# A change to a kernel

A Trainium2 kernel in raw Bass. Each change is traced through the code before it is run; then its result is given, and at the end why.

## The inputs

From the reference program:

~~~python
kernel_name = 'mk_sandwich_d2_jaxref_r8_1e046e'
~~~

The reference program's inputs, by name, type and shape:

~~~text
L0_attn_x: float32 [2, 512, 256]
L0_attn_wq: float32 [256, 256]
L0_attn_wk: float32 [64, 256]
L0_attn_wv: float32 [64, 256]
L0_attn_wo: float32 [256, 256]
L0_ffn_W1: float32 [1024, 256]
L0_ffn_W2: float32 [256, 1024]
L0_ffn_W3: float32 [1024, 256]
L1_attn_Wk: float32 [256, 256]
L1_attn_bk: float32 [256]
L1_attn_Wv: float32 [256, 256]
L1_attn_bv: float32 [256]
L1_attn_Wr: float32 [256, 256]
L1_attn_br: float32 [256]
L1_attn_Wo: float32 [256, 256]
L1_attn_bo: float32 [256]
L1_attn_tmk: float32 [256]
L1_attn_tmv: float32 [256]
L1_attn_tmr: float32 [256]
L1_attn_u: float32 [256]
L1_attn_w: float32 [256]
L1_ffn_gate_w: float32 [256, 32]
L1_ffn_wg: float32 [32, 256, 96]
L1_ffn_wu: float32 [32, 256, 96]
L1_ffn_wd: float32 [32, 96, 256]
L1_ffn_sg: float32 [256, 704]
L1_ffn_su: float32 [256, 704]
L1_ffn_sd: float32 [704, 256]
L1_ffn_seg: float32 [256, 1]
~~~

## The kernel

This version passes the check below. Parts that the changes do not touch are left out, as marked.

~~~python
from contextlib import ExitStack, contextmanager
import numpy as np
import concourse.bass as bass
from concourse import mybir
F32 = mybir.dt.float32
F32R = mybir.dt.float32r
BF16 = mybir.dt.bfloat16
U32 = mybir.dt.uint32
ALU = mybir.AluOpType
ACT = mybir.ActivationFunctionType
AX = mybir.AxisListType
P = 128
D = 256
DC = D // P
B, T = 2, 512
N = B * T
TILES = N // P
TPB = T // P
NKV, GQ, HD = 8, 4, 8
NG = B * NKV
HID = 1024
HC = HID // P
# ... lines 23 to 31 left out
class Chain:
    def __init__(self, eng, sem):
        self.eng, self.sem, self.n, self.off = eng, sem, 0, 0
    def step(self, ins):
        ins.then_inc(self.sem, 1)
        self.n += 1
        return ins
# ... lines 39 to 42 left out
        before = self.n
# ... lines 44 to 48 left out
def need(eng, sem, value):
    if not isinstance(value, int) or value > 0:
        eng.wait_ge(sem, value)
def sandwich_kernel(nc, x, consts, wq, wk, wv, wo, w1, w3, w2, mix_w, vecs, bo, route_w, moe_w,
                    select, out):
    ctx = ExitStack()
    with ctx:
        def sem(name):
            return ctx.enter_context(nc.semaphore(name))
        at = [(nc.sbuf_base + 31) // 32 * 32]
        SIZE = {F32: 4, F32R: 4, BF16: 2, U32: 4}
        def sb(name, shape, dt):
            size = int(np.prod(shape[1:])) * SIZE[dt]
            t = nc.alloc_sbuf_tensor_at(name, shape, dt, offset=at[0])
            at[0] += (size + 31) // 32 * 32
            assert at[0] <= nc.sbuf_usable_end, (name, at[0])
            return t
        xa = sb("xa", [P, TILES, D], F32)
        xb = sb("xb", [P, TILES, D], F32)
        ident = sb("ident", [P, P], F32)
        identb = sb("identb", [P, P], BF16)
        had = sb("had", [P, P], F32)
        hadr = sb("hadr", [P, P], F32R)
        ones = sb("ones", [P, P], F32)
        zero = sb("zero", [P, 1, 1], F32)
        waited = sb("waited", [P, 3], F32)
        hide_cols = sb("hide_cols", [P, P], BF16)
        halfneg = sb("halfneg", [P, TILES], F32)
        st6 = sb("st6", [P, TILES, 6], F32)
        mv = sb("mv", [P, TILES, 2], F32)
        ve = sb("ve", [P, TILES], F32)
        rstd = sb("rstd", [P, TILES], F32)
        nmr = sb("nmr", [P, TILES], F32)
        nmrz = sb("nmrz", [P, TILES], F32)
        asum = sb("asum", [P, 4], F32)
        wsc = sb("wsc", [P, 4], F32)
        qsc = sb("qsc", [P, 1], F32)
        wsg_at = at[0]
        wsg = sb("wsg", [P, 4, DC * D], F32R)
        w2hi = sb("w2hi", [P, HC, D], F32R)
        w2lo = sb("w2lo", [P, HC, D], F32R)
        att_at = at[0]
        att = sb("att", [P, NG * TPB * 32], F32)
        vec = sb("vec", [P, 8, DC], F32)
        omt = sb("omt", [P, 3, DC], F32)
        ubk = sb("ubk", [P, DC], F32)
        ubw = sb("ubw", [P, DC], F32)
        nwd = sb("nwd", [P, DC], F32)
        so2 = sb("so2", [P, 1], F32)
        def place(start, *wanted):
            at[0] = start
            made = [sb(*w) for w in wanted]
            return made, at[0]
        region = at[0]
        (q_all, k_all, v_all), stage = place(
            region, ("q_all", [P, NG * GQ * T], BF16), ("k_all", [P, NG * T], BF16),
            ("v_all", [P, NG * TPB * 32], F32))
        (probs, v_now, o_cols), end = place(
            stage, ("probs", [P, 2, 10, T], F32), ("v_now", [P, 2, TPB, 32], F32),
            ("o_cols", [P, 2, T], F32))
        (kparts1,), _ = place(end - 2 * T * 4, ("kparts1", [64, 3, T], BF16))
        (negm, negr, m3, mrow, rsum), region_end = place(
            end, ("negm", [P, 2, TPB, GQ], F32), ("negr", [P, 2, TPB, GQ], F32),
            ("m3", [P, 2, TPB, 3, GQ], BF16), ("mrow", [3 * GQ, 2, T], BF16),
            ("rsum", [P, 2, TPB, GQ], F32))
        (xn0, cols0_hi, cols0_lo, w2b, wraw, qf), end = place(
            stage, ("xn0", [P, TPB, D], F32), ("cols0_hi", [P, DC, N], F32R),
            ("cols0_lo", [P, DC, N], F32R), ("w2b", [P, HC, D], F32),
            ("wraw", [P, 4, DC * D], F32), ("qf", [P, DC, T], F32))
        assert end <= region_end
        (qparts0, kf, kparts0, w2a), _ = place(
            region_end, ("qparts0", [P, 3, DC, T], BF16), ("kf", [64, T], F32),
            ("kparts0", [64, 3, T], BF16), ("w2a", [P, HC, D], F32))
        (qparts1,), _ = place(att_at, ("qparts1", [P, 3, DC, T], BF16))
        qparts, kparts = (qparts0, qparts1), (kparts0, kparts1)
        (w1hi, w3hi, w1lo, w3lo), half_q = place(
            region, ("w1hi", [P, DC, HID], F32R), ("w3hi", [P, DC, HID], F32R),
            ("w1lo", [P, DC, HID], F32R), ("w3lo", [P, DC, HID], F32R))
        (w1raw, w3raw), _ = place(half_q - 2 * DC * HID * 4, ("w1raw", [P, DC, HID], F32),
                                  ("w3raw", [P, DC, HID], F32))
        (cols_hi, cols_lo, rows, rwhi, rwlo, sg, hf, select_sb), end = place(
            half_q, ("cols_hi", [P, DC, N], F32R), ("cols_lo", [P, DC, N], F32R),
            ("rows", [P, TILES, D], F32), ("rwhi", [P, 4, DC, D], F32R),
            ("rwlo", [P, 4, DC, D], F32R), ("sg", [P, 2, T], F32), ("hf", [P, 2, T], F32),
            ("select_sb", [P, MC * P], BF16))
        assert end <= stage
        (rwraw,), _ = place(half_q + 4 * DC * N * 4, ("rwraw", [P, 4, DC, D], F32))
        (h_hi, h_lo), end = place(stage, ("h_hi", [P, 2, T], F32R), ("h_lo", [P, 2, T], F32R))
        mixing = end
        (xT, mix, mixed, m_hi, m_lo, ct, iota), end = place(
# ... lines 139 to 142 left out
        (gate_hi, gate_lo, bo_sb), end = place(
            end, ("gate_hi", [P, DC, RW], F32R), ("gate_lo", [P, DC, RW], F32R),
            ("bo_sb", [P, D], F32))
        (logits, top8, topi, topf, wtop, wsum, comb, eq, cb), end = place(
            end, ("logits", [P, TILES, RW], F32), ("top8", [P, TILES, 8], F32),
            ("topi", [P, TILES, 8], U32), ("topf", [P, TILES, 8], F32),
# ... lines 149 to 151 left out
        (gate_raw, logits_t), end = place(end, ("gate_raw", [P, DC, RW], F32),
                                          ("logits_t", [RW, T], F32))
        (decay, gain), _ = place(mixing, ("decay", [P, DC, T], F32), ("gain", [P, DC, T], F32))
        (num, den), _ = place(mixing + DC * (T + 8 + T) * 4, ("num", [P, DC, T], F32),
                              ("den", [P, DC, T], F32))
        (mraw,), _ = place(wsg_at, ("mraw", [P, PLACES, 3 * D], F32))
        (mslot_hi, mslot_lo), end = place(region, ("mslot_hi", [P, PLACES, 3 * D], F32R),
                                          ("mslot_lo", [P, PLACES, 3 * D], F32R))
        assert end <= half_q
        ps = ctx.enter_context(nc.psum_tensor("ps", [P, 8, 512], F32))
        q_dram = nc.dram_tensor("q_parts_scratch", (3, D, N), BF16).ap()
        k_dram = nc.dram_tensor("k_parts_scratch", (3, 3 * NKV * HD, N), BF16).ap()
        x_rows = x.rearrange("(t p) d -> p t d", p=P)
        out_rows = out.rearrange("(t p) d -> p t d", p=P)
        s_x = [sem("x0_loaded"), sem("x1_loaded")]
        s_const = sem("consts_loaded")
        s_constb = sem("bf16_consts_loaded")
        s_w = sem("attn_weights_loaded")
        s_dve = sem("vector_order")
        s_pool = sem("pool_order")
        s_ready = sem("pool_constants_ready")
        ln_var = sem("ln_variance_ready")
        ln_rstd = sem("ln_rstd_ready")
        ln_rows = sem("ln_rows_ready")
        tr_done = sem("rows_transposed")
        hi_done = sem("cols_hi_ready")
        lo_done = sem("cols_lo_ready")
        s_abs = sem("weight_abs_sums_ready")
        s_tot = sem("weight_totals_ready")
        s_sign = sem("weight_signs_ready")
        s_scale = sem("weight_scales_ready")
        q_mm = sem("q_product_done")
# ... lines 184 to 193 left out
        s1_full = sem("score_rows_full")
        s1_read = sem("score_rows_read")
# ... lines 196 to 252 left out
        wkv_lo = sem("wkv_lo_ready")
        z_biased = sem("z_biased")
        logit_cols = sem("routing_logits_as_columns")
        logit_copied = sem("routing_logits_copied")
        route_mm = sem("routing_logits_as_rows")
        route_ex = sem("routing_exponent_ready")
        route_exp = sem("routing_exp_done")
        route_rows = sem("routing_rows_ready")
        route_t = sem("routing_transposed")
        route_cols = sem("routing_cols_ready")
        m_loaded = [sem(f"expert_chunk_loaded_{i}") for i in range(PLACES)]
        m_hi_ready = sem("expert_hi_ready")
        m_lo_ready = sem("expert_lo_ready")
# ... lines 266 to 273 stand in the diff
        SLOTS = NG + 4
        MT_AT, MROW_AT, OT_AT, DIV_AT, PV_AT, OC_AT = 3, 4, 1, 3, 7, 9
        FIRST, PAIRS = 4, 4
        def slots(eng, body, per=None):
            for n in range(FIRST):
                body(n, n % 2, n // 2)
            with (eng.Fori(0, PAIRS) if per is None else eng.loop(PAIRS, per)) as i:
                body(i * 2 + FIRST, 0, i + FIRST // 2)
                body(i * 2 + (FIRST + 1), 1, i + FIRST // 2)
            for n in range(FIRST + 2 * PAIRS, SLOTS):
                body(n, n % 2, n // 2)
        def has(n, lag):
            return not isinstance(n, int) or 0 <= n - lag < NG
# ... lines 287 to 298 left out
            return ps[:, z_bank(part, b) + t // 2, (t % 2) * D:(t % 2 + 1) * D]
        block = ctx.enter_context(nc.Block())
        @block.sync
        def _(sp):
            for b in range(B):
                sp.dma_start(xa[:, b * TPB:(b + 1) * TPB, :],
                             x_rows[:, b * TPB:(b + 1) * TPB, :]).then_inc(s_x[b], 16)
                if b == 0:
                    sp.dma_start(ident[:], consts[:, 0:P]).then_inc(s_const, 16)
            for n, w in enumerate((wq, wk, wv, wo)):
                cols = w.shape[1]
                sp.dma_start(wraw[:, n, 0:DC * cols],
                             w.rearrange("(k p) o -> p k o", p=P)).then_inc(s_w, 16)
            sp.dma_start(w2a[:, :, :], w2.rearrange("(c p) d -> p c d", p=P)).then_inc(s_w2, 16)
            sp.dma_start(had[:, :], consts[:, 2 * P:3 * P]).then_inc(s_w2, 16)
            sp.dma_start(vec[:, :, :], vecs).then_inc(s_vec, 16)
            def spill(b):
                sp.wait_ge(k_split, b + 1)
                for i in range(3):
                    rows_i = slice(i * NKV * HD, (i + 1) * NKV * HD)
                    sp.dma_start(
                        k_dram[:, rows_i, b * T:(b + 1) * T].rearrange("j r t -> r j t"),
                        kparts[b][:, :, :]).then_inc(k_spilled, 16)
                sp.wait_ge(q_split, DC * (b + 1))
                for i in range(3):
                    sp.dma_start(
                        q_dram[i, :, b * T:(b + 1) * T].rearrange("(m p) t -> p m t", p=P),
                        qparts[b][:, i, :, :]).then_inc(q_spilled, 16)
            def load_k(b):
                sp.wait_ge(k_spilled, 48 * (b + 1))
                if b == 0:
                    sp.wait_ge(s_ready, 3)
                for j in range(3):
                    sp.dma_start(
                        k_all[24 * j:24 * j + 24, b * NKV * T:(b + 1) * NKV * T]
# ... lines 334 to 336 left out
            def load_q(g, par, turn):
                need(sp, q_in[par], turn * 48)
                for j in range(3):
                    sp.dma_start(
                        q_all[24 * j:24 * j + 24, bass.ds(g * (GQ * T), GQ * T)]
                        .rearrange("r (h t) -> r h t", h=GQ),
                        q_dram[:, :, bass.ds(g // NKV * T, T)]
                        .rearrange("i (d h) t -> (i d) h t", d=HD)
                        [:, bass.ds(g % NKV * GQ, GQ), :]).then_inc(q_in[par], 16)
            spill(0)
            load_k(0)
            sp.wait_ge(q_spilled, 48)
            load_q(0, 0, 0)
            load_q(1, 1, 0)
            def slot(n, par, pair):
                if has(n, 1):
                    g = n - 1
                    need(sp, mrow_ready, g + 1)
                    for i in range(3):
                        sp.dma_start(
                            q_all[72 + i:73 + i, bass.ds(g * (GQ * T), GQ * T)]
                            .rearrange("o (h t) -> o h t", h=GQ),
                            mrow[GQ * i:GQ * i + GQ, par ^ 1, :]).then_inc(m_in[par ^ 1], 16)
                if isinstance(n, int) and n == 0:
                    spill(1)
                if isinstance(n, int) and n == 1:
                    load_k(1)
                if isinstance(n, int) and n == FIRST - 1:
                    sp.wait_ge(q_spilled, 48 * B)
                if not isinstance(n, int) or n + 2 < NG:
                    load_q(n + 2, par, pair + 1)
                after = n - (FIRST + 2 * PAIRS) if isinstance(n, int) else -1
                if after == 0:
                    sp.wait_ge(st_full, 10 * NKV)
                if 0 <= after < DC:
                    w, dst = ((w1, w1raw), (w3, w3raw))[after]
                    for k in range(DC):
                        sp.dma_start(dst[:, k, :], w[k * P:(k + 1) * P, :])\
                            .then_inc(s_post[after], 16)
                if after == DC:
                    sp.dma_start(rwraw[:, :, :, :], mix_w.rearrange("w (k p) o -> p w k o", p=P))\
                        .then_inc(s_rw, 16)
            slots(sp, slot)
            sp.wait_ge(att_ready, NG)
            sp.dma_start(gate_raw[:, :, :], route_w.rearrange("(k p) o -> p k o", p=P))\
                .then_inc(s_tail, 16)
            sp.dma_start(iota[:, :], consts[:, 3 * P:3 * P + E]).then_inc(s_tail, 16)
            sp.dma_start(bo_sb[:, :], bo.to_broadcast((P, D))).then_inc(s_tail, 16)
            sp.wait_ge(z_done, 2)
            def load_chunk(v, place):
                if not isinstance(v, int) or v >= PLACES:
                    sp.wait_ge(m_lo_ready, v - (PLACES - 1))
                elif v == 2:
                    sp.wait_ge(down_done, B * HC)
                sp.dma_start(mraw[:, place, :],
                             moe_w[bass.ds(v % MC, 1)].rearrange("o p f -> p (o f)"))\
                    .then_inc(m_loaded[place], 16)
            for v in range(PLACES):
                load_chunk(v, v)
            with sp.Fori(1, MC * B // PLACES) as i:
                for r in range(PLACES):
                    load_chunk(i * PLACES + r, r)
            for b in range(B):
                sp.wait_ge(x_new, 3 * B + b + 1)
                sp.dma_start(out_rows[:, b * TPB:(b + 1) * TPB, :],
                             xa[:, b * TPB:(b + 1) * TPB, :]).then_inc(s_out, 16)
            sp.wait_ge(s_out, 16 * B)
        @block.gpsimd
        def _(pool):
            chain = Chain(pool, s_pool)
            chain.step(pool.memset(zero[:], 0.0))
            chain.settle()
            none = zero[:, :, :].to_broadcast((P, TPB, GQ))
            pool.memset(ones[:], 1.0).then_inc(s_ready, 1)
            pool.memset(halfneg[:], -0.5).then_inc(s_ready, 1)
            pool.wait_ge(s_ready, 2)
            pool.dma_start(identb[:], consts[:, 0:P]).then_inc(s_constb, 16)
            pool.dma_start(hide_cols[:], consts[:, P:2 * P]).then_inc(s_constb, 16)
            def power(n):
                b = n if n < 2 else NORMS[n // 2 - 1][1] if n < 14 else n - 14
                h = slice(b * TPB, (b + 1) * TPB)
                pool.wait_ge(ln_var, n + 1)
                pool.tensor_tensor(rstd[:, h], ve[:, h], halfneg[:, h], ALU.pow)\
                    .then_inc(ln_rstd, 1)
            power(0)
            pool.wait_ge(ln_rstd, 1)
            pool.memset(k_all[64:96, :].bitcast(U32), 0x3F803F80).then_inc(s_ready, 1)
            pool.wait_ge(s_ready, 3)
            power(1)
            chain.step(pool.memset(v_all[:, :], 0.0))
            chain.settle()
            pool.memset(v_all[:, :].rearrange("p (a c) -> p a c", c=32)[:, :, HD:HD + 1],
                        1.0).then_inc(s_ready, 1)
            pool.wait_ge(s_ready, 4)
            pool.wait_ge(s_w2, 32)
            src, dst = w2a, w2b
            for width in (1, 2, 4):
                a4 = src[:, :, :].rearrange("p (n two w) d -> p n two (w d)", two=2, w=width)
                b4 = dst[:, :, :].rearrange("p (n two w) d -> p n two (w d)", two=2, w=width)
                chain.step(pool.tensor_tensor(b4[:, :, 0], a4[:, :, 0], a4[:, :, 1], ALU.add))
                ins = pool.tensor_tensor(b4[:, :, 1], a4[:, :, 0], a4[:, :, 1], ALU.subtract)
                if width < 4:
                    chain.step(ins)
                    chain.settle()
                else:
                    ins.then_inc(butterfly, 1)
# ... lines 443 to 446 left out
            def await_units(g, k, count):
                need(pool, st_exp, g * 10 + count)
                chain.step(pool.tensor_tensor(waited[:, k:k + 1], zero[:, :, 0], zero[:, :, 0],
                                              ALU.add))
            def hide(par, first, last, column, width):
                tiles = probs[:, par, first:last, :].rearrange("p u (b c) -> p (u b) c", c=width)
                tiles = tiles[:, :, column:column + P]
                pool.affine_select(
                    out=tiles, in_=tiles, compare_op=ALU.is_ge, fill=0.0, base=0,
                    pattern=[[0, GQ], [1, P]], channel_multiplier=-1).then_inc(hidden, 1)
            def slot(n, par, pair):
                if isinstance(n, int) and n == NG + 1:
                    power(2)
                if has(n, 2):
                    chain.settle()
                    await_units(n - 2, 0, 4)
                    hide(par, 0, 4, 0, T)
                    await_units(n - 2, 1, 8)
                    hide(par, 4, 8, 0, T)
# ... lines 466 to 472 stand in the diff
                    chain.settle()
                    chain.step(pool.tensor_tensor(negr[:, par, :, :], negm[:, par, :, :],
                                                  m3[:, par, :, 0, :], ALU.subtract))
                    chain.settle()
                    chain.step(pool.tensor_tensor(m3[:, par, :, 1, :], negr[:, par, :, :],
                                                  none, ALU.add))
                    chain.settle()
                    pool.tensor_tensor(m3[:, par, :, 2, :], negr[:, par, :, :],
                                       m3[:, par, :, 1, :], ALU.subtract).then_inc(msplit, 1)
                if has(n, 2):
                    await_units(n - 2, 2, 10)
                    hide(par, 8, 10, 0, T // 2)
                after = n - (FIRST + 2 * PAIRS) if isinstance(n, int) else -1
                if after in (0, 1):
                    pool.wait_ge(w2_hi_done, 2)
                    c = slice(after * HC // 2, (after + 1) * HC // 2)
                    pool.tensor_tensor(w2lo[:, c, :], w2a[:, c, :], w2hi[:, c, :].bitcast(F32),
# ... lines 490 to 496 left out
                if isinstance(n, int) and n == NG + 1:
# ... lines 498 to 502 left out
            pool.wait_ge(pv_done, NG)
# ... lines 504 to 519 left out
            def chunk_low(v, place):
                pool.wait_ge(m_hi_ready, v + 1)
                pool.tensor_tensor(mslot_lo[:, place, :], mraw[:, place, :],
                                   mslot_hi[:, place, :].bitcast(F32), ALU.subtract)\
# ... lines 524 to 551 left out
        def _(dve):
            chain = Chain(dve, s_dve)
            def rows_of_batch(b):
# ... lines 555 to 561 left out
                for t in range(TPB):
                    u = b * TPB + t
                    dve.tensor_scalar(xn0[:, t, :], xa[:, u, :], rstd[:, u:u + 1], nmr[:, u:u + 1],
                                      ALU.mult, ALU.add).then_inc(ln_rows, 1)
# ... lines 566 to 572 left out
            for b in range(B):
# ... lines 574 to 581 left out
                dve.tensor_scalar(ve[:, h], mv[:, h, 1], LN_EPS, None, ALU.add).then_inc(ln_var, 1)
# ... lines 583 to 585 left out
            for n in range(4):
                cols = DC * (64 if n in (1, 2) else D)
                dve.tensor_reduce(asum[:, n:n + 1], wraw[:, n, 0:cols], AX.X, ALU.add,
# ... lines 589 to 601 left out
            for q, v in enumerate(MIXES):
                chain.step(dve.tensor_scalar(omt[:, q, :], vec[:, v, :], -1.0, 1.0,
                                             ALU.mult, ALU.add))
            chain.step(dve.tensor_tensor(ubk[:, :], vec[:, UK, :], vec[:, BK, :], ALU.add))
# ... lines 606 to 632 left out
            def out_stats(part, b):
# ... lines 634 to 640 left out
                if part == 2:
                    for pair in range(2):
                        dve.tensor_tensor(
                            rows[:, b * TPB + 2 * pair:b * TPB + 2 * pair + 2, :],
                            ps[:, z_bank(part, b) + pair, :].rearrange("p (t d) -> p t d", t=2),
                            bo_sb[:, :].unsqueeze(1).to_broadcast((P, 2, D)), ALU.add)\
# ... lines 647 to 651 left out
                if part == 0:
                    dve.tensor_scalar(ve[:, h], mv[:, h, 1], so2[:, 0:1], LN_EPS,
                                      ALU.mult, ALU.add).then_inc(ln_var, 1)
                else:
                    dve.tensor_scalar(ve[:, h], mv[:, h, 1], LN_EPS, None, ALU.add)\
                        .then_inc(ln_var, 1)
            def out_apply(part, b):
# ... lines 659 to 670 left out
                for t in range(b * TPB, (b + 1) * TPB):
                    z = rows[:, t, :] if part == 2 else z_tile(part, b, t - b * TPB)
                    dve.scalar_tensor_tensor(new[:, t, :], z, rstd[:, t:t + 1], old[:, t, :],
                                             ALU.mult, ALU.add).then_inc(z_read, 1)
                if part < 3:
                    dve.wait_ge(z_read, (NORMS.index((part, b)) + 1) * TPB)
                    statistics(b, lambda t: new[:, b * TPB + t, :])
                    dve.tensor_scalar(ve[:, h], mv[:, h, 1], LN_EPS, None, ALU.add)\
                        .then_inc(ln_var, 1)
            def in_apply(part, b):
                new = (xb, xa)[part % 2]
                h = slice(b * TPB, (b + 1) * TPB)
                dve.wait_ge(ln_rstd, 2 * NORMS.index((part, b)) + 4)
                chain.step(dve.scalar_tensor_tensor(nmr[:, h], mv[:, h, 0], -1.0, rstd[:, h],
                                                    ALU.mult, ALU.mult))
                chain.settle()
                for t in range(b * TPB, (b + 1) * TPB):
                    dve.tensor_scalar(rows[:, t, :], new[:, t, :], rstd[:, t:t + 1],
                                      nmr[:, t:t + 1], ALU.mult, ALU.add).then_inc(rows_ready, 1)
            def split_low(turn, b):
                for k in range(DC):
                    dve.wait_ge(cols_h, DC * TURNS[turn, b] + k + 1)
                    dve.tensor_tensor(cols_lo[:, k, b * T:(b + 1) * T],
                                      ps[:, col_bank(turn, b, k), :],
# ... lines 695 to 710 stand in the diff
                        need(dve, pv_done, g - 1)
                        dve.tensor_scalar(v_now[:, par, :, :].rearrange("p s c -> p (s c)"),
                                          v_all[:, bass.ds(g * (TPB * 32), TPB * 32)],
                                          1.0, None, ALU.mult).then_inc(v_ready, 1)
                    if u == MROW_AT and has(n, 1):
                        g = n - 1
                        need(dve, mt_full, g + 1)
                        need(dve, m_in[par ^ 1], (pair - 1 + par) * 48)
                        dve.tensor_copy(mrow[:, par ^ 1, :], mt_bank)\
                            .then_inc(mrow_ready, 1)
                    if u == DIV_AT and has(n, 4):
                        g = n - 4
                        need(dve, ot_full, g + 1)
                        o4 = ps[:, 7, :].rearrange("p (s h c) -> p s h c", s=TPB, h=GQ)
                        chain.step(dve.reciprocal(rsum[:, par, :, :], o4[:, :, :, HD]))
                        chain.settle()
                        dve.tensor_tensor(
                            att4[:, bass.ds(g // 4 * TPB, TPB), bass.ds(g % 4 * 32, 32)]
                            .rearrange("p s (h d) -> p s h d", h=GQ),
                            o4[:, :, :, 0:HD],
                            rsum[:, par, :, :].unsqueeze(3).to_broadcast((P, TPB, GQ, HD)),
                            ALU.mult).then_inc(att_ready, 1)
                if isinstance(n, int) and n == FIRST - 1:
                    dve.wait_ge(q_spilled, 48 * B)
                if isinstance(n, int) and n == NG:
                    split_low(0, 0)
                if isinstance(n, int) and n == NG + 1:
                    out_stats(0, 0)
                    out_apply(0, 0)
                if isinstance(n, int) and n == NG + 2:
                    in_apply(0, 0)
            mt_bank = ps[0:3 * GQ, 6, 0:T // 2].bitcast(BF16)
# ... lines 743 to 746 left out
            def mlp_unit(u):
                par, bank = u % 2, 2 * (u % 2)
# ... lines 749 to 752 left out
                dve.tensor_tensor(hf[:, par, :], sg[:, par, :], ps[:, bank + 1, :], ALU.mult)\
# ... lines 754 to 759 left out
            def mixes(b, q):
                for k in range(DC):
# ... lines 762 to 765 left out
                    dve.scalar_tensor_tensor(
                        mixed[:, (3 * b + q) % 2, k, :], xT[:, k, 1:T + 1],
                        vec[:, MIXES[q], k:k + 1], mix[:, k, :], ALU.mult, ALU.add)\
                        .then_inc(mix_done, 1)
            def read_keys(b):
                dve.wait_ge(mix_done, 3 * (b + 1) * DC)
                for m in range(DC):
                    dve.wait_ge(proj_k, 2 * b + m + 1)
                    dve.tensor_scalar(decay[:, m, :], ps[:, 4 + 2 * b + m, :], ubk[:, m:m + 1],
                                      vec[:, WD, m:m + 1], ALU.add, ALU.max).then_inc(k_read, 1)
                    dve.tensor_scalar(gain[:, m, :], ps[:, 4 + 2 * b + m, :], ubw[:, m:m + 1],
                                      0.0, ALU.add, ALU.min).then_inc(k_read, 1)
            def scan(b, m, step):
                if step == 0:
# ... lines 780 to 782 left out
                    dve.scalar_tensor_tensor(num[:, m, :], ps[:, 4 + 2 * b + m, :],
                                             vec[:, BV, m:m + 1], gain[:, m, :], ALU.add,
                                             ALU.mult).then_inc(v_read, 1)
                    chain.step(dve.tensor_tensor_scan(den[:, m, :], decay[:, m, :],
                                                      gain[:, m, :], 0.0, ALU.mult, ALU.add))
                    dve.wait_ge(v_read, 2 * b + m + 1)
                    chain.step(dve.tensor_tensor_scan(num[:, m, :], decay[:, m, :],
                                                      num[:, m, :], 0.0, ALU.mult, ALU.add))
# ... lines 791 to 794 left out
                elif step == 3:
# ... lines 796 to 800 left out
                    dve.scalar_tensor_tensor(den[:, m, :], ps[:, 4 + 2 * b + m, :],
                                             vec[:, BR, m:m + 1], num[:, m, :], ALU.add,
# ... lines 803 to 812 left out
            dve.wait_ge(pv_done, NG)
# ... lines 814 to 867 left out
            def route_weights(b):
# ... lines 869 to 871 left out
                chain.step(dve.tensor_reduce(wsum[:, h, 0], wtop[:, h, 0:TOPK], AX.X, ALU.add))
                chain.step(dve.tensor_scalar(wsum[:, h, 1], wtop[:, h, TOPK], 1.0, None, ALU.add))
# ... lines 874 to 891 left out
                chain.step(dve.tensor_reduce(
                    comb[:, :, 0:E], eq[:, :, :, :].rearrange("p t k e -> p t e k"), AX.X,
                    ALU.add))
# ... lines 895 to 966 left out
        def _(act):
# ... lines 968 to 978 left out
            for b in range(B):
# ... lines 980 to 990 left out
                act.wait_ge(s_ready, 4)
                act.mul(v_all[:, :].rearrange("p (g s c) -> p s g c", g=NG, c=32)
# ... lines 993 to 1003 left out
            def shift(part, b):
# ... lines 1005 to 1007 left out
                for t in range(b * TPB, (b + 1) * TPB):
                    if part == 3:
                        act.wait_ge(z_read, 3 * TILES + t + 1)
                    ins = act.activation(new[:, t, :], new[:, t, :], ACT.Identity,
                                         bias=nmrz[:, t:t + 1])
                ins.then_inc(x_new, 1)
            def slot(n, par, pair):
                for u in range(10):
                    if has(n, 2):
                        g = n - 2
                        if u == 0:
                            need(act, pv_done, g - 1)
                        need(act, st_full, g * 10 + u + 1)
                        act.activation(probs[:, par, u, :], ps[:, 4 + u % 2, :], ACT.Exp)\
                            .then_inc(st_exp, 1)
                    if u == OC_AT and has(n, 3):
                        g = n - 3
                        if isinstance(n, int) and n == 3:
                            act.wait_ge(k_spilled, 48 * B)
                        need(act, pv_done, g + 1)
                        need(act, ot_full, g - 1)
                        act.copy(o_cols[:, par ^ 1, :], ps[:, 7, :]).then_inc(o_copied, 1)
                if isinstance(n, int) and n == 0:
# ... lines 1031 to 1036 left out
                if isinstance(n, int) and n in (NG - 2, NG - 1):
                    raw, hi = ((w1raw, w1hi), (w3raw, w3hi))[n - NG + 2]
                    act.wait_ge(s_post[n - NG + 2], 16 * DC)
                    act.copy(hi[:, :, :], raw[:, :, :]).then_inc(w13_hi, 1)
                if isinstance(n, int) and n == NG:
# ... lines 1042 to 1046 left out
            def silu(u, bank, par):
                act.wait_ge(up_g, u + 1)
                act.activation(sg[:, par, :], ps[:, bank, :], ACT.Silu).then_inc(silu_done, 1)
            def high(u, par):
                act.wait_ge(mul_done, u + 1)
                need(act, down_done, u - 1)
# ... lines 1053 to 1058 left out
            def mixes(b, q):
# ... lines 1060 to 1062 left out
                for k in range(DC):
                    need(act, mix_done, first + k - 1)
# ... lines 1065 to 1088 left out
            def chunk_high(v, place, turn):
                act.wait_ge(m_loaded[place], turn * 16 + 16)
                need(act, down_done, v + (B * HC - PLACES + 1) if not isinstance(v, int)
                     else max(v - PLACES, -2) + 1 + B * HC)
                act.copy(mslot_hi[:, place, :], mraw[:, place, :]).then_inc(m_hi_ready, 1)
            for u in range(B * HC - 2):
                par = u % 2
                need(act, mul_done, u - 1)
# ... lines 1097 to 1156 left out
                    expert(i * 4 + (HC * B + MC + 2 + r), (MC + 2 + r) % 4, r % 2)
                    chunk_high(i * 4 + (MC + 4 + r), (MC + 4 + r) % PLACES,
                               i + (MC + 4 + r) // PLACES)
            for v in range(2 * MC - 4, 2 * MC):
                expert(v + HC * B, v % 4, v % 2)
                if v + 2 < 2 * MC:
                    chunk_high(v + 2, (v + 2) % PLACES, (v + 2) // PLACES)
            shift(3, 1)
        @block.tensor
        def _(pe):
            pe.wait_ge(s_ready, 1)
            pe.wait_ge(s_abs, 4)
            pe.matmul(ps[:, 7, 0:4], ones[:, :], asum[:, :], start=True, stop=True)\
                .then_inc(s_tot, 1)
            pe.wait_ge(s_const, 16)
            pe.wait_ge(s_constb, 32)
            for b in range(B):
                for k in range(DC):
                    for t in range(TPB):
                        pe.wait_ge(ln_rows, b * TPB + t + 1)
                        mm = pe.transpose(ps[:, 2 * b + k, t * P:(t + 1) * P],
                                          xn0[:, t, k * P:(k + 1) * P], ident[:, :])
                    mm.then_inc(tr_done, 1)
            pe.wait_ge(s_sign, 4)
            pe.wait_ge(s_scale, 1)
            for b in range(B):
                cs = slice(b * T, (b + 1) * T)
                pe.wait_ge(lo_done, 2 * b + 2)
                parts = [(k, c) for k in range(DC) for c in (cols0_hi, cols0_lo)]
                for n, (k, c) in enumerate(parts):
                    mm = pe.matmul(ps[0:64, 2 * b, :], wsg[:, 1, k * 64:(k + 1) * 64],
                                   c[:, k, cs], start=(n == 0), stop=(n == 3))
                mm.then_inc(kv_mm, 1)
                for m in range(DC):
                    for n, (k, c) in enumerate(parts):
                        mm = pe.matmul(ps[:, 4 + 2 * b + m, :],
                                       wsg[:, 0, k * D + m * P:k * D + (m + 1) * P],
                                       c[:, k, cs], start=(n == 0), stop=(n == 3))
                    mm.then_inc(q_mm, 1)
                for t in range(TPB):
                    ts = slice(b * T + t * P, b * T + (t + 1) * P)
                    for n, (k, c) in enumerate(parts):
                        mm = pe.matmul(ps[:, 2 * b + 1, t * 64:(t + 1) * 64], c[:, k, ts],
                                       wsg[:, 2, k * 64:(k + 1) * 64],
                                       start=(n == 0), stop=(n == 3))
                mm.then_inc(kv_mm, 1)
# ... lines 1203 to 1217 stand in the diff
                need(pe, st_exp, g * 10 + u - 1)
                for kt, h, c in PIECES[u]:
                    w = T - kt * P
                    mm = pe.matmul(ps[:, 4 + u % 2, c:c + w],
                                   k_all[0:75, bass.ds(g * T + kt * P, P)],
                                   q_all[0:75, bass.ds(g * (GQ * T) + (h * T + kt * P), w)],
                                   start=True, stop=True)
                mm.then_inc(st_full, 1)
            def transposes(turn, b, tile):
                for k in range(DC):
                    for t in range(TPB):
                        mm = pe.transpose(ps[:, col_bank(turn, b, k), t * P:(t + 1) * P],
                                          tile(t, k), ident[:, :])
# ... lines 1231 to 1236 left out
            def out_product(b):
                pe.wait_ge(cols_l, DC * TURNS[0, b] + DC)
                for t in range(TPB):
                    ts = slice(b * T + t * P, b * T + (t + 1) * P)
                    for n, (k, c) in enumerate((k, c) for k in range(DC)
# ... lines 1242 to 1250 left out
            def down(part, b, u, par, w_hi, w_lo, start):
                pe.wait_ge(h_lo_done, u + 1)
                for t in range(TPB):
                    ts = slice(t * P, (t + 1) * P)
                    pairs = ((h_hi, w_hi), (h_lo, w_hi), (h_hi, w_lo))
                    for n, (h, w) in enumerate(pairs):
# ... lines 1257 to 1260 left out
            mt_bank = ps[0:3 * GQ, 6, 0:T // 2].bitcast(BF16)
            def slot(n, par, pair):
                if has(n, 2):
                    need(pe, m_in[par], pair * 48)
                if isinstance(n, int) and n == SLOTS - 1:
                    pe.wait_ge(rows_ready, TPB)
                    transposes(1, 0, rows_tile(0))
                for u in range(12):
                    if has(n, 0):
                        g = n
                        if u == 0:
                            need(pe, q_in[par], pair * 48 + 48)
# ... lines 1273 to 1279 stand in the diff
                        g = n - 1
                        if isinstance(n, int) and n == 1:
                            pe.wait_ge(w2_hi_done, 1)
                        need(pe, msplit, g + 1)
                        need(pe, mrow_ready, g)
                        for s in range(TPB):
                            mm = pe.transpose(mt_bank[:, s * P:(s + 1) * P],
                                              m3[:, par ^ 1, s, :, :].rearrange("p i h -> p (i h)"),
                                              identb[:, :])
                        mm.then_inc(mt_full, 1)
                    if u == OT_AT and has(n, 4):
                        g = n - 4
                        need(pe, o_copied, g + 1)
                        for s in range(TPB):
                            mm = pe.transpose(ps[:, 7, s * P:(s + 1) * P],
                                              o_cols[:, par, s * P:(s + 1) * P], ident[:, :])
                        mm.then_inc(ot_full, 1)
                    if isinstance(n, int) and n == 0 and u == 6:
                        pe.wait_ge(butterfly, 3)
                        pe.wait_ge(w2_split, 1)
                        for c in range(4):
                            for j, half in enumerate((w2hi, w2lo)):
                                mm = pe.matmul(
                                    ps[:, 4 + c, :], hadr[:, :],
                                    half[:, 2 * c:2 * c + 2, :].rearrange("p c d -> p (c d)"),
                                    start=(j == 0), stop=(j == 1))
# ... lines 1306 to 1312 stand in the diff
                    if PV_AT <= u < PV_AT + TPB and has(n, 3):
                        g, kt = n - 3, u - PV_AT
                        if kt == 0:
                            need(pe, att_ready, g)
                            need(pe, v_ready, g + 1)
                            need(pe, hidden, g * 4 + 4)
                        for h in range(GQ):
                            un, c = WHERE[kt, h]
                            mm = pe.matmul(ps[32 * h:32 * h + 32, 7, kt * P:T],
                                           v_now[:, par ^ 1, kt, :],
                                           probs[:, par ^ 1, un, c:c + T - kt * P],
                                           start=(kt == 0), stop=(kt == TPB - 1))
                        if kt == TPB - 1:
                            mm.then_inc(pv_done, 1)
            def mlp_up(u):
                b, j, bank = u // HC, u % HC, 2 * (u % 2)
                cs = slice(b * T, (b + 1) * T)
                js = slice(j * P, (j + 1) * P)
                for w, (hi, lo) in enumerate(((w1hi, w1lo), (w3hi, w3lo))):
                    need(pe, silu_done if w == 0 else mul_done, u - 1)
                    for k in range(DC):
                        mm = three_passes(ps[:, bank + w, :], hi[:, k, js], lo[:, k, js],
# ... lines 1335 to 1344 left out
            pe.wait_ge(att_ready, NG)
# ... lines 1346 to 1348 left out
            pe.wait_ge(pv_done, NG)
            def project(b, q, w, bank, done):
                pe.wait_ge(mix_lo, (3 * b + q + 1) * DC)
                for m in range(DC):
                    ms = slice(m * P, (m + 1) * P)
                    for k in range(DC):
                        mm = three_passes(ps[:, bank + m, :], rwhi[:, w, k, ms],
# ... lines 1356 to 1368 left out
            def mix_out(b):
                for k, t in [(0, 0), (0, 1), (0, 2), (0, 3), (1, 0), (1, 1), (1, 2), (1, 3)]:
# ... lines 1371 to 1374 left out
                    for n, (c, w) in enumerate(pairs):
# ... lines 1376 to 1393 left out
            def route_columns(b):
                pe.wait_ge(route_rows, b + 1)
                for t in range(TPB):
                    mm = pe.transpose(
                        ps[:, 5 + 2 * b, 0:T // 2].bitcast(BF16)[:, t * P:(t + 1) * P],
                        cb[:, t, :], identb[:, :])
                mm.then_inc(route_t, 1)
            def expert_up(v, r, b, chunk):
# ... lines 1402 to 1416 left out
                need(pe, t_done, v)
                if isinstance(v, int) and v == 0:
                    route_columns(0)
                if isinstance(chunk, int) and chunk == 0:
                    pe.wait_ge(route_cols, b + 1)
                pe.matmul(ps[:, (3 * r + 2) % 4, :], select_sb[:, bass.ds(chunk * P, P)],
# ... lines 1423 to 1488 left out
def kernel(**inputs):
# ... lines 1490 to 1504 left out
    place = _np.arange(P)
# ... lines 1506 to 1508 left out
    hide = _np.where(place[None, :] > place[:, None], _np.float32(MASKED), _np.float32(0))
    consts = _np.concatenate([
        _np.eye(P), hide, had, _np.tile(_np.arange(E), (P, 1))], axis=1)
# ... lines 1512 to 1523 left out
    arrays = {
        "x": a["L0_attn_x"].reshape(N, D),
        "consts": consts.astype(_np.float32),
        "wq": by_part(a["L0_attn_wq"].T, NKV * GQ), "wk": by_part(a["L0_attn_wk"].T, NKV),
# ... lines 1528 to 1548 left out
~~~

## The check

Each version is built for the chip and then run in the instruction-level simulator with its race detector on. The run must end, and the outputs must be finite and agree with the reference within bounds. A version can fail by a data race, a semaphore race, a deadlock, NaN or inf, wrong values, a read of memory that it has not written, or a refusal by the build. The simulator fills memory that was never written with NaN and refuses most reads of bytes that still belong to an earlier tile.

## Change 1, to the kernel above

~~~diff
--- before.py
+++ after.py
@@ -266,8 +266,8 @@
         bc_full = sem("routing_broadcast_done")
         t_done = sem("hidden_product_done")
         s_out = sem("out_stored")
-        UNITS = ([(3, h, 1) for h in range(4)] + [(2, h, 1) for h in range(4)]
-                 + [(1, 0, 2), (1, 2, 2), (0, 0, 2), (0, 2, 2)])
+        UNITS = [(3, 0, 1), (3, 2, 1), (2, 0, 1), (2, 2, 1), (1, 0, 2), (0, 0, 2)]
+        ROW_UNITS = len(UNITS)
         PIECES = ([[(0, h, 0)] for h in range(4)] + [[(1, h, 0), (3, h, 384)] for h in range(4)]
                   + [[(2, 0, 0), (2, 1, 256)], [(2, 2, 0), (2, 3, 256)]])
         WHERE = {(t, h): (u, c) for u, pieces in enumerate(PIECES) for t, h, c in pieces}
@@ -466,7 +466,7 @@
                     hide(par, 4, 8, 3 * P, T)
                 if has(n, 0):
                     g = n
-                    need(pool, s1_read, g * 12 + 12)
+                    need(pool, s1_read, (g + 1) * ROW_UNITS)
                     need(pool, mt_full, g - 1)
                     chain.step(pool.tensor_tensor(m3[:, par, :, 0, :], negm[:, par, :, :],
                                                   none, ALU.add))
@@ -695,16 +695,19 @@
                                       cols_hi[:, k, b * T:(b + 1) * T].bitcast(F32),
                                       ALU.subtract).then_inc(cols_l, 1)
             def slot(n, par, pair):
-                for u, (qt, h0, nh) in enumerate(UNITS):
-                    if has(n, 0):
+                for u in range(12):
+                    if has(n, 0) and u % 2 == 0:
                         g = n
+                        pair_of, (qt, h0, each) = u // 2 % 2, UNITS[u // 2]
                         if u == 0:
                             need(dve, msplit, g - 1)
-                        need(dve, s1_full, g * 12 + u + 1)
+                        need(dve, s1_full, g * ROW_UNITS + u // 2 + 1)
                         w = (qt + 1) * P
                         dve.tensor_reduce(
-                            negm[:, par, qt, h0:h0 + nh],
-                            ps[:, u % 4, 0:nh * w].rearrange("p (h t) -> p h t", h=nh),
+                            negm[:, par, qt, h0:h0 + 2 * each]
+                            .rearrange("p (k h) -> p k h", k=2),
+                            ps[:, 2 * pair_of:2 * pair_of + 2, 0:each * w]
+                            .rearrange("p k (h t) -> p k h t", h=each),
                             AX.X, ALU.max, negate=True).then_inc(s1_read, 1)
                     if u == 2 and has(n, 2):
                         g = n - 2
@@ -1203,15 +1206,15 @@
             pe.wait_ge(q_scaled, 2 * B)
             pe.wait_ge(v_stored, B)
             def score_rows(g, u):
-                qt, h0, nh = UNITS[u]
-                need(pe, s1_read, g * 12 + u - 3)
+                qt, h0, each = UNITS[u]
+                need(pe, s1_read, g * ROW_UNITS + u - 1)
                 w = (qt + 1) * P
-                for h in range(h0, h0 + nh):
-                    c = (h - h0) * w
-                    pe.matmul(ps[:, u % 4, c:c + w],
+                for h in range(h0, h0 + 2 * each):
+                    bank, c = 2 * (u % 2) + (h - h0) // each, (h - h0) % each * w
+                    pe.matmul(ps[:, bank, c:c + w],
                               q_all[0:72, bass.ds(g * (GQ * T) + (h * T + qt * P), P)],
                               k_all[0:72, bass.ds(g * T, w)], start=True, stop=False)
-                    mm = pe.matmul(ps[:, u % 4, c + w - P:c + w], identb[:, :], hide_cols[:, :],
+                    mm = pe.matmul(ps[:, bank, c + w - P:c + w], identb[:, :], hide_cols[:, :],
                                    start=False, stop=True)
                 mm.then_inc(s1_full, 1)
             def score_cols(g, u):
@@ -1273,7 +1276,8 @@
                             for b in range(B):
                                 if not isinstance(g, int) or g // NKV == b:
                                     pe.wait_ge(k_in[b], 48)
-                        score_rows(g, u)
+                        if u % 2 == 0:
+                            score_rows(g, u // 2)
                     if has(n, 2) and 1 <= u <= 10:
                         score_cols(n - 2, u - 1)
                     if u == MT_AT and has(n, 1):
@@ -1306,7 +1310,7 @@
                             mm.then_inc(w2_mm, 1)
                     if isinstance(n, int) and n == NG and u == 2:
                         pe.wait_ge(att_ready, NKV)
-                        pe.wait_ge(s1_read, 12 * NG)
+                        pe.wait_ge(s1_read, ROW_UNITS * NG)
                         transposes(0, 0, att_tile(0))
                     if isinstance(n, int) and n == NG + 1 and u == 2:
                         out_product(0)
~~~

### Trace

1. The hunks, in the diff's order.
- Constants: `UNITS` shrinks from twelve entries to six, and `ROW_UNITS = len(UNITS)` is 6. `PIECES` and `WHERE` are untouched.
- Pool slot: the wait on `s1_read` goes from `g * 12 + 12` to `(g + 1) * ROW_UNITS`.
- Vector slot: the loop becomes `range(12)` with a reduce on even u. It reads two PSUM banks and writes `2 * each` columns of `negm`, with a new `s1_full` count.
- PE `score_rows`: new `s1_read` count, new bank and column for each head.
- PE slot: `score_rows(g, u // 2)` on even u.
- PE at n == NG: waits for `ROW_UNITS * NG`, which is 96, instead of 192.

2. Does each (query tile, head) still get exactly one score row block? With v the unit number, `bank, c = 2 * (u % 2) + (h - h0) // each, (h - h0) % each * w` gives:
- v=0 (3,0,1): w=512, heads 0 and 1 in banks 0 and 1.
- v=1 (3,2,1): heads 2 and 3 in banks 2 and 3.
- v=2 (2,0,1): w=384, heads 0 and 1 in banks 0 and 1.
- v=3 (2,2,1): heads 2 and 3 in banks 2 and 3.
- v=4 (1,0,2): w=256, heads 0 and 1 in bank 0 at columns 0 and 256, heads 2 and 3 in bank 1.
- v=5 (0,0,2): w=128, heads 0 and 1 in bank 2 at columns 0 and 128, heads 2 and 3 in bank 3.
All 16 combinations occur once. The largest end column is 512, so no matmul leaves its bank.

3. Does the reduce read what those matmuls wrote? At loop index u=2v, `pair_of` is `u // 2 % 2`, which is v%2, and `UNITS[u // 2]` is the same entry. For v=4 the input is `ps[:, 0:2, 0:512]`, split as k=2, h=2, t=256. The output is `negm[:, par, 1, 0:4]` split as k=2, h=2, so head = 2k+h, matching bank (h//2) and column (h%2)*256. For v=1, k=2, h=1, t=512 goes into columns 2:4, so bank 2 is head 2 and bank 3 is head 3. For v=3 only columns 0:384 of each bank are read, all of them written. The mapping is right.

4. Is the operand legal? The input has three free dimensions, and the output has two. The printed `comb` reduce has the same rank: "p t e k" in, [p, t, e] out. The Trainium skill's errata page states that one instruction may read several PSUM banks on trn2. Bank stride is 512 elements within a partition, and the partition dimension stays first. There is one PSUM input, in fp32, and an SBUF output. No rule is broken.

5. Accumulation bits: the QK matmul has `start=True`, then the mask matmul has `start=False` on the last 128 columns, `c + w - P` to `c + w`. In v=4, head 1 in bank 0 starts after head 0 has finished both its matmuls. By the PSUM page a `first_mm` clears only bits of the whole bank, not data. Head 0 has no later accumulation, so its sums stand. The mask for head 1 lands where head 1's own write set the bits. The order inside the `for h` loop closes this.

6. Can PE overwrite a bank pair before Vector has read it? Let G = 6g+v. The pair alternates with v, and 6 is even, so parity carries across slots: the last user of the pair is G-2. Its read brings `s1_read` to G-1, and `need(pe, s1_read, g * ROW_UNITS + u - 1)` waits for exactly that.
- g=0: v=0 waits -1 and v=1 waits 0, both no wait; v=2 waits for 1, the read of v=0.
- g=7, v=0: waits for 41, reads 0..40, and unit 40 is slot 6's v=4 on banks 0 and 1.
- g=15, v=5: waits for 94, reads 0..93, the last being v=3 on banks 2 and 3.
While Vector reads one pair PE writes the other, so bank collisions are also excluded.

7. Does the reduce start only after both banks are filled? `mm.then_inc(s1_full, 1)` sits on the unit's last matmul, and the TensorE page says matmuls complete in program order. Vector waits for `g * ROW_UNITS + u // 2 + 1`: 1 for the first, 43 for g=7 v=0, 96 for the last. PE increments once per unit, 96 in all. Closed by equality.

8. First writes of banks 0-3 against their earlier readers: bank 1 is now written at PE u=0 instead of u=1, and bank 3 at u=2 instead of u=3. In slot 0 no wait stood between the old u=0 and u=3, since `u - 3` was at most 0 and MT work needs n of at least 1. The guards `q_scaled`, `v_stored`, `q_in`, `k_in` precede all four banks as before. The evacuation code is left out, but no ordering edge was removed here.

9. Can the new order deadlock? PE at even index u needs reads through v-2, made at Vector's index u-4. The old unit u needed the read at index u-4 too. Across slots, v=0 needs the prior slot's v=4 at index 8, and v=1 needs index 10, which are the old positions. Work moved forward on PE, from odd u to the preceding even u, waits on no later Vector position. Vector at index u waits for PE's index u, as before. The interleaved items at u=2, 3 and 4 remain, because `range(12)` still visits 3 for `DIV_AT`, and PE still visits 1, 3 and 7..10. No cycle is added.

10. Pool reads all of `negm` for slot g after `(g + 1) * ROW_UNITS`: 6 for g=0, 48 for g=7, 96 for g=15. The six Vector increments per slot reach exactly that. Reuse of `negm[:, par]` is held by `need(dve, msplit, g - 1)` at u == 0, which stays before the first write.

11. Transposes at n == NG wait for 96, the final count, so banks are free. `s1_read` is incremented by Vector alone in the printed lines, and `s1_full` by PE alone.

12. Names: `pair_of` does not shadow `pair`, which `mrow` still uses. `nh` has no printed use left. The loop's `per` argument is only partly visible; the reduces are not `chain.step` calls, so chain counts do not change. A left-out wait on a count of 12 units per slot would hang, but no printed line shows one, and the printed ones were all converted.

13. Weighing: bank maps, counts and operand shapes all agree. The riskiest new access is the two-bank Vector read beside PE writes, closed by `need(pe, s1_read, g * ROW_UNITS + u - 1)`. The forecast is a pass, with the left-out lines as the remaining risk.

Verdict before the run: it passes the check (chance of passing: 91 in 100).

### Result

The version passed the check. It also gave the right result on a Trainium2 chip.

## Why change 1 passed

A near version failed with a data race:

~~~text
RaceCondition: Single-core race (core 0)
WRITE(spent_102) without proper synchronization with prior op WRITE(spent_102) which is DVE instruction #74, but this WRITE is only synchronized with DVE instructions through #72.
[cut]
~~~

From that version to this one (the hunks that bear on the fault; 9 others are left out):

~~~diff
--- before.py
+++ after.py
@@ -121,5 +121,4 @@
             ("kparts0", [64, 3, T], BF16), ("w2a", [P, HC, D], F32))
         (qparts1,), _ = place(att_at, ("qparts1", [P, 3, DC, T], BF16))
-        (spent,), _ = place(region_end + 3 * DC * T * 2, ("spent", [P, T], BF16))
         qparts, kparts = (qparts0, qparts1), (kparts0, kparts1)
         (w1hi, w3hi, w1lo, w3lo), half_q = place(
@@ -270,6 +267,6 @@
         t_done = sem("hidden_product_done")
         s_out = sem("out_stored")
-        UNITS = ([(3, h, 1) for h in range(4)] + [(2, h, 1) for h in range(4)]
-                 + [(1, 0, 2), (1, 2, 2), (0, 0, 2), (0, 2, 2)])
+        UNITS = [(3, 0, 1), (3, 2, 1), (2, 0, 1), (2, 2, 1), (1, 0, 2), (0, 0, 2)]
+        ROW_UNITS = len(UNITS)
         PIECES = ([[(0, h, 0)] for h in range(4)] + [[(1, h, 0), (3, h, 384)] for h in range(4)]
                   + [[(2, 0, 0), (2, 1, 256)], [(2, 2, 0), (2, 3, 256)]])
@@ -471,10 +467,10 @@
                 if has(n, 0):
                     g = n
-                    need(pool, s1_read, g * 12 + 12)
+                    need(pool, s1_read, (g + 1) * ROW_UNITS)
                     need(pool, mt_full, g - 1)
-                    chain.step(pool.tensor_tensor(m3[:, par, :, 0, :], maxes[:, par, :, :],
+                    chain.step(pool.tensor_tensor(m3[:, par, :, 0, :], negm[:, par, :, :],
                                                   none, ALU.add))
                     chain.settle()
-                    chain.step(pool.tensor_tensor(negr[:, par, :, :], maxes[:, par, :, :],
+                    chain.step(pool.tensor_tensor(negr[:, par, :, :], negm[:, par, :, :],
                                                   m3[:, par, :, 0, :], ALU.subtract))
                     chain.settle()
@@ -700,21 +696,18 @@
                                       ALU.subtract).then_inc(cols_l, 1)
             def slot(n, par, pair):
-                for u, (qt, h0, nh) in enumerate(UNITS):
-                    if has(n, 0):
+                for u in range(12):
+                    if has(n, 0) and u % 2 == 0:
                         g = n
+                        pair_of, (qt, h0, each) = u // 2 % 2, UNITS[u // 2]
                         if u == 0:
                             need(dve, msplit, g - 1)
-                        if isinstance(n, int) and n == 0 and u == 0:
-                            dve.wait_ge(s_hide_zero, 1)
-                            dve.wait_ge(s_hide, 16)
-                        need(dve, s1_full, g * 12 + u + 1)
+                        need(dve, s1_full, g * ROW_UNITS + u // 2 + 1)
                         w = (qt + 1) * P
-                        for h in range(h0, h0 + nh):
-                            ins = dve.tensor_tensor_reduce(
-                                spent[:, 0:w], ps[:, u % 4, (h - h0) * w:(h - h0 + 1) * w],
-                                hide_rows[:, TPB - 1 - qt:TPB, :].rearrange("p s c -> p (s c)"),
-                                1.0, -3.0e38, ALU.add, ALU.max,
-                                accum_out=maxes[:, par, qt, h:h + 1])
-                        ins.then_inc(s1_read, 1)
+                        dve.tensor_reduce(
+                            negm[:, par, qt, h0:h0 + 2 * each]
+                            .rearrange("p (k h) -> p k h", k=2),
+                            ps[:, 2 * pair_of:2 * pair_of + 2, 0:each * w]
+                            .rearrange("p k (h t) -> p k h t", h=each),
+                            AX.X, ALU.max, negate=True).then_inc(s1_read, 1)
                     if u == 2 and has(n, 2):
                         g = n - 2
@@ -1214,13 +1207,14 @@
             pe.wait_ge(v_stored, B)
             def score_rows(g, u):
-                qt, h0, nh = UNITS[u]
-                need(pe, s1_read, g * 12 + u - 3)
+                qt, h0, each = UNITS[u]
+                need(pe, s1_read, g * ROW_UNITS + u - 1)
                 w = (qt + 1) * P
-                for h in range(h0, h0 + nh):
-                    c = (h - h0) * w
-                    mm = pe.matmul(
-                              ps[:, u % 4, c:c + w],
+                for h in range(h0, h0 + 2 * each):
+                    bank, c = 2 * (u % 2) + (h - h0) // each, (h - h0) % each * w
+                    pe.matmul(ps[:, bank, c:c + w],
                               q_all[0:72, bass.ds(g * (GQ * T) + (h * T + qt * P), P)],
-                              k_all[0:72, bass.ds(g * T, w)], start=True, stop=True)
+                              k_all[0:72, bass.ds(g * T, w)], start=True, stop=False)
+                    mm = pe.matmul(ps[:, bank, c + w - P:c + w], identb[:, :], hide_cols[:, :],
+                                   start=False, stop=True)
                 mm.then_inc(s1_full, 1)
             def score_cols(g, u):
~~~

The tightest place is PSUM reuse. With `G = 6g+v`, unit G takes the bank pair last used by G-2, and `need(pe, s1_read, g * ROW_UNITS + u - 1)` asks for G-1 reads. Each reduce counts once, so Vector has finished that pair before PE writes it again.

The near version broke on the Vector output side. Each `dve.tensor_tensor_reduce` also wrote its elementwise result to the one scratch `spent[:, 0:w]`. No wait on the earlier Vector write separated these. The message names the write in `#74` as unordered, with synchronization only through `#72`. PE's wait for `g * 12 + u - 3` on `s1_read` reaches back only to the unit four before, so the `s1_full` wait does not order the writes of the three units just before. The second head of an `nh` of 2 had no wait at all before it.

The rule comes from the message: queue order on Vector does not by itself order two writes of the same bytes for the checker.

Here `dve.tensor_reduce` has no scratch. Within a slot its six outputs `negm[:, par, qt, h0:h0 + 2 * each]` are disjoint. Reuse of a `par` half is ordered by `need(dve, msplit, g - 1)`, since Pool splits only after `(g + 1) * ROW_UNITS` reads. The near version's harm on a chip was not run; no printed line reads `spent`.

The trace in hindsight. The forecast was right. Step 6 decided it: the recounted waits are 0 (no wait, since the pair has no earlier reader in the loop) for g=0 v=1, 41 for g=7 v=0 and 94 for g=15 v=5, the last two each waiting for the pair's last reader. Steps 2 and 3 give the disjoint `negm` columns, and step 10 the reuse guard, so the near version's kind of overlap is absent, though back-to-back Vector writes were not named as a risk. Step 8 rested on left-out evacuation lines, step 12 on a possible left-out wait on twelve units, and step 4 on a page's remark plus the rank of the `comb` reduce. The pass settles these doubts for the checker; the separate chip run gave the right result for the two-bank operand.

To carry over. When PSUM reads are merged into larger units, recount each full and read wait over the bank pairs, and check that successive Vector instructions write disjoint bytes or have between them a wait that covers the earlier write or an explicit drain, scratch outputs included.
